# A change to a kernel

A Trainium2 kernel in Tile for eight cores. Each change is traced through the code before it is run; then its result is given, and at the end why.

## The inputs

From the reference program:

~~~python
kernel_name = 'mk_xattn_ffn_d2_seqx_r4_b75a77'
~~~

The reference program's inputs, by name, type and shape, before any split over the cores:

~~~text
x: bfloat16 [16, 256, 256]
ctx_1024: bfloat16 [16, 256, 256]
L0_ffn_gate_w: bfloat16 [256, 8]
L0_ffn_gate_b: bfloat16 [8]
L0_ffn_w1: bfloat16 [8, 256, 1024]
L0_ffn_b1: bfloat16 [8, 1024]
L0_ffn_w2: bfloat16 [8, 1024, 256]
L0_ffn_b2: bfloat16 [8, 256]
L1_xattn_w_q: bfloat16 [256, 256]
L1_xattn_w_kv: bfloat16 [512, 256]
L1_xattn_w_out: bfloat16 [256, 256]
L1_xattn_b_out: bfloat16 [256]
L1_ffn_w1: bfloat16 [1024, 256]
L1_ffn_b1: bfloat16 [1024]
L1_ffn_w2: bfloat16 [256, 1024]
L1_ffn_b2: bfloat16 [256]
~~~

## The kernel

This version passes the check below.

~~~python
import ml_dtypes
import numpy as np
from concourse import mybir
F32 = mybir.dt.float32
BF16 = mybir.dt.bfloat16
U32 = mybir.dt.uint32
F16 = mybir.dt.float16
ACTF = mybir.ActivationFunctionType
OP = mybir.AluOpType
AX = mybir.AxisListType
H, DK, D, E, FF, HID = 16, 16, 256, 8, 1024, 1024
EPS = 1e-5
def input_shard_spec():
    every = ("core_a", "core_b", "hbm")
    return {"x": (every, None, None), "ctx_1024": (every, None, None)}
def kernel(tc, ins, outs):
    nc = tc.nc
    V, S, G, T = nc.vector, nc.scalar, nc.gpsimd, nc.tensor
    out = outs[0]
    from contextlib import ExitStack
    with ExitStack() as stack, ExitStack() as stack2:
        cpool = stack.enter_context(tc.tile_pool(name="consts", bufs=1))
        wk = stack.enter_context(tc.tile_pool(name="work", bufs=2))
        ps = stack.enter_context(tc.psum_pool(name="psum", bufs=1))
        def const(shape, dt, name):
            return cpool.tile(shape, dt, name=name)
        xf = ins["x"][:, :, :].flatten_outer_dims()
        cf = ins["ctx_1024"][:, :, :].flatten_outer_dims()
        xsb = const([128, 4, D], BF16, "xsb")
        csb = const([128, 4, D], BF16, "csb")
        ctxT = const([128, 2, 512], BF16, "ctxT")
        wqT = const([128, 2, D], BF16, "wqT")
        wkvT = const([128, 2, 2 * D], BF16, "wkvT")
        woT = const([128, 2, D], BF16, "woT")
        w1fT = const([128, 2, HID], BF16, "w1fT")
        w2fT = const([128, 8, D], BF16, "w2fT")
        b1T = const([128, 1, 64], BF16, "b1T")
        par = (np.arange(128) // 16) % 2
        cst = np.concatenate([np.stack([1.0 - par, par], 1), np.tile(np.arange(8.0), (128, 1)),
                              np.full((128, 4), -0.5)], 1).astype(np.float32)
        cst_t = nc.inline_tensor(cst, name="c_misc")
        ident_t = nc.inline_tensor(np.eye(128).astype(ml_dtypes.bfloat16), name="c_ident")
        heads = np.arange(128) // 16
        same_t = nc.inline_tensor(np.concatenate([heads[:, None] == np.arange(8)[None], heads[:, None] == heads[None]],
                                                 1).astype(ml_dtypes.bfloat16), name="c_heads")
        same = const([128, 136], BF16, "same")
        cm = const([128, 14], F32, "cm")
        pmask, iota8, mhalf = cm[:, 0:2], cm[:, 2:10], cm[:, 10:14]
        identb = const([128, 128], BF16, "identb")
        gw = const([128, 2, E], BF16, "gw")
        gb = const([128, E], BF16, "gb")
        b2e = const([E, D], BF16, "b2e")
        bo = const([128, D], BF16, "bo")
        b2f = const([128, D], BF16, "b2f")
        b1f = const([128, HID], BF16, "b1f")
        w1_sb = [const([128, 2, FF], BF16, f"w1_{e}") for e in range(E)]
        w2_sb = [const([128, 8, D], BF16, f"w2_{e}") for e in range(E)]
        v0 = const([128, 4, H, 17], BF16, "v0")
        v1 = const([128, 4, H, 17], BF16, "v1")
        zero = const([128, 512], BF16, "zero")
        junk = const([128, 1], F32, "junk")
        ones = const([128, 512], BF16, "ones")
        def load_expert(e):
            nc.sync.dma_start(out=w1_sb[e][:], in_=ins["L0_ffn_w1"][e, :, :].rearrange("(c p) f -> p c f", p=128))
            nc.sync.dma_start(out=w2_sb[e][:], in_=ins["L0_ffn_w2"][e, :, :].rearrange("(c p) d -> p c d", p=128))
        def load_rows(q, dst, src, hb):
            q.dma_start(out=dst[:, 2 * hb:2 * hb + 2, :],
                        in_=src[hb * 256:(hb + 1) * 256, :].rearrange("(b p) d -> p b d", p=128))
        G.memset(bo[:], 0.0)
        G.memset(b1f[:], 0.0)
        load_rows(nc.sync, xsb, xf, 0)
        nc.sync.dma_start_transpose(out=ctxT[:], in_=cf)
        nc.scalar.dma_start(out=cm[:], in_=cst_t[:])
        nc.scalar.dma_start(out=identb[:], in_=ident_t[:])
        load_rows(nc.scalar, csb, cf, 0)
        load_rows(nc.scalar, xsb, xf, 1)
        load_rows(nc.scalar, csb, cf, 1)
        nc.sync.dma_start_transpose(out=wkvT[:], in_=ins["L1_xattn_w_kv"][:, :])
        nc.sync.dma_start_transpose(out=wqT[:], in_=ins["L1_xattn_w_q"][:, :])
        nc.scalar.dma_start(out=gw[:], in_=ins["L0_ffn_gate_w"][:, :].rearrange("(c p) e -> p c e", p=128))
        nc.scalar.dma_start(out=gb[:], in_=ins["L0_ffn_gate_b"][:].partition_broadcast(128))
        nc.sync.dma_start_transpose(out=b1T[:], in_=ins["L0_ffn_b1"][:, :].rearrange("e (c p) -> (e c) p", p=128))
        load_expert(0)
        load_expert(1)
        nc.sync.dma_start(out=same[:], in_=same_t[:])
        nc.sync.dma_start(out=b2e[:], in_=ins["L0_ffn_b2"][:, :])
        nc.sync.dma_start(out=bo[0:1, :], in_=ins["L1_xattn_b_out"][:].unsqueeze(0))
        nc.sync.dma_start(out=b2f[:], in_=ins["L1_ffn_b2"][:].partition_broadcast(128))
        nc.sync.dma_start(out=b1f[0:1, :], in_=ins["L1_ffn_b1"][:].unsqueeze(0))
        for e in range(2, E):
            load_expert(e)
        nc.sync.dma_start_transpose(out=woT[:], in_=ins["L1_xattn_w_out"][:, :])
        nc.sync.dma_start_transpose(out=w1fT[:], in_=ins["L1_ffn_w1"][:, :])
        nc.sync.dma_start_transpose(out=w2fT[:], in_=ins["L1_ffn_w2"][:, :])
        x1 = const([128, 4, D], F32, "x1")
        acc = const([128, 4, D], F32, "acc")
        x3 = x1
        send = [const([128, n, D], BF16, f"send{i}") for i, n in enumerate((2, 1, 1))]
        k1T = const([128, 2, 512], BF16, "k1T")
        w2q = const([128, 8, D], BF16, "w2q")
        bqh = const([128, D], F16, "bqh")
        b1c = const([128, 64], F32, "b1c")
        def mm(shape, dt=F32):
            return ps.tile(shape, dt, name="mm", tag="mm", bufs=2)
        def layernorm(src, nb, dst):
            st = wk.tile([128, nb, 6], F32, name="st", tag="st")
            mv = wk.tile([128, nb, 2], F32, name="mv", tag="mv")
            for i in range(nb):
                V.bn_stats(out=st[:, i, :], in_=src[:, i, :])
                V.bn_aggr(out=mv[:, i, :], in_=st[:, i, :])
            rs = wk.tile([128, nb], F32, name="rs", tag="rs")
            G.tensor_scalar(out=rs[:], in0=mv[:, :, 1], scalar1=EPS, scalar2=None, op0=OP.add)
            G.tensor_tensor(out=rs[:], in0=rs[:], in1=mhalf[:, :nb], op=OP.pow)
            for i in range(nb):
                V.tensor_scalar(out=dst[:, i, :], in0=src[:, i, :], scalar1=mv[:, i, 0:1], scalar2=rs[:, i:i + 1],
                                op0=OP.subtract, op1=OP.mult)
        def transposes(src, nb):
            t = mm([128, 1024], BF16)
            for c in range(2):
                for i in range(nb):
                    o = (c * nb + i) * 128
                    T.transpose(t[:, o:o + 128], src[:, i, c * 128:(c + 1) * 128], identb[:])
            return t[:, :2 * nb * 128].rearrange("p (c n) -> p c n", c=2)
        def masked(psrc, qm):
            for c in range(2):
                for k in range(2):
                    V.tensor_scalar(out=qm[c][:, k, :], in0=psrc[:, c, :], scalar1=pmask[:, k:k + 1],
                                    scalar2=None, op0=OP.mult)
        def warm(func):
            S.activation(out=junk[:], in_=pmask[:, 0:1], func=func)
        def qtiles(nq):
            return [wk.tile([128, 2, nq], BF16, name=f"qm{c}", tag=f"qm{c}") for c in range(2)]
        def quant43(src, dst, n, relu, X):
            u = wk.tile([128, n], F32, name="fq_u", tag="fqu")
            s = wk.tile([128, n], F32, name="fq_s", tag="fqs")
            q = wk.tile([128, n], BF16, name="fq_q", tag="fqq")
            mag = src
            if not relu:
                V.scalar_tensor_tensor(out=u[:], in0=src, scalar=-1.0, in1=src, op0=OP.mult, op1=OP.max)
                mag = u[:]
            V.tensor_scalar(out=u[:], in0=mag, scalar1=2.0 ** -6, scalar2=2.0 ** 20, op0=OP.max, op1=OP.mult)
            if relu:
                V.scalar_tensor_tensor(out=s[:], in0=src, scalar=0.0, in1=u[:], op0=OP.max, op1=OP.add)
            else:
                V.tensor_tensor(out=s[:], in0=src, in1=u[:], op=OP.add)
            X.tensor_tensor(out=q[:], in0=s[:], in1=u[:], op=OP.subtract)
            X.tensor_scalar(out=dst, in0=q[:], scalar1=2.0 ** 120, scalar2=2.0 ** -120, op0=OP.mult, op1=OP.mult)
        def attention(qm, kT, vaug, b0, nb, avs):
            nq = nb * 128
            kc, vb = (b0 // 2) * 256, (b0 // 2) * 2
            units = [(c, rp, kb) for c in range(2) for rp in range(2) for kb in range(2)]
            exs = {}
            def qk(u):
                c, rp, kb = units[u]
                sc = ps.tile([128, 2, 512], F32, name="sc", tag="sc", bufs=2)
                for j in range(2):
                    r = (2 * rp + j) * 32
                    T.matmul(sc[:, j, :2 * nq], lhsT=kT[r:r + 32, c, kc + kb * 128:kc + kb * 128 + 128],
                             rhs=qm[c][r:r + 32, :, :], start=True, stop=True)
                ex = wk.tile([128, 2, 512], BF16, name="ex", tag="ex", bufs=3)
                S.activation(out=ex[:, :, :2 * nq], in_=sc[:, :, :2 * nq], func=ACTF.Exp, scale=0.25)
                exs[u] = ex
            def av(u):
                c, rp, kb = units[u]
                ex = exs.pop(u)
                if u == 0:
                    for i in range(nb):
                        avs.append(ps.tile([128, H * 17], F32, name=f"av{i}", tag="av", bufs=2))
                for j in range(2):
                    for par in range(2):
                        h = c * 8 + (2 * rp + j) * 2 + par
                        for i in range(nb):
                            T.matmul(avs[i][:, h * 17:(h + 1) * 17],
                                     lhsT=ex[:, j, par * nq + i * 128:par * nq + (i + 1) * 128],
                                     rhs=vaug[:, vb + kb, h, :], start=(u == 0 and j == 0 and par == 0),
                                     stop=(u == 7 and j == 1 and par == 1), skip_group_check=True)
            return [(lambda u=u: qk(u), lambda u=u: av(u)) for u in range(8)]
        def safe_attention(qm, kT, vaug, b0, nb, avs):
            kc, vb = (b0 // 2) * 256, (b0 // 2) * 2
            def head(h):
                c, r = h // 8, (h % 8) // 2 * 32
                if h == 0:
                    for i in range(nb):
                        avs.append(ps.tile([128, H * 17], F32, name=f"sav{i}", tag="av", bufs=2))
                for i in range(nb):
                    sc = mm([128, 256])
                    T.matmul(sc[:], lhsT=qm[c][r:r + 32, h % 2, i * 128:(i + 1) * 128], rhs=kT[r:r + 32, c, kc:kc + 256],
                             start=True, stop=True)
                    nm = wk.tile([128, 1], F32, name="nm", tag="nm")
                    V.reduce_max(out=nm[:], in_=sc[:], axis=AX.X)
                    V.tensor_scalar(out=nm[:], in0=nm[:], scalar1=-0.25, scalar2=None, op0=OP.mult)
                    pr = wk.tile([128, 256], BF16, name="pr", tag="pr")
                    S.activation(out=pr[:], in_=sc[:], func=ACTF.Exp, scale=0.25, bias=nm[:])
                    t = ps.tile([128, 2, 128], BF16, name="spt", tag="sc", bufs=2)
                    for kb in range(2):
                        T.transpose(t[:, kb, :], pr[:, kb * 128:(kb + 1) * 128], identb[:])
                    pT = wk.tile([128, 2, 128], BF16, name="pT", tag="pT")
                    V.tensor_copy(out=pT[:], in_=t[:])
                    for kb in range(2):
                        T.matmul(avs[i][:, h * 17:(h + 1) * 17], lhsT=pT[:, kb, :], rhs=vaug[:, vb + kb, h, :],
                                 start=(h == 0 and kb == 0), stop=(h == H - 1 and kb == 1), skip_group_check=True)
            return [lambda h=h: head(h) for h in range(H)]
        def normalize(avs, dsts):
            rcs = []
            for av in avs:
                a = av[:].rearrange("p (h d) -> p h d", d=17)
                rcs.append(wk.tile([128, H, 1], F32, name="rc", tag="rc"))
                V.reciprocal(out=rcs[-1][:], in_=a[:, :, 16:17])
            for av, rc, dst in zip(avs, rcs, dsts):
                a = av[:].rearrange("p (h d) -> p h d", d=17)
                V.tensor_tensor(out=dst, in0=a[:, :, 0:16], in1=rc[:].to_broadcast([128, H, 16]), op=OP.mult)
        def attn0(g, attention=attention):
            b0, nb = 2 * g, 2
            xn = wk.tile([128, nb, D], BF16, name="xn", tag="xn")
            layernorm(xsb[:, b0:b0 + nb, :], nb, xn)
            qm = qtiles(nb * 128)
            avs = []
            def begin():
                masked(transposes(xn, nb), qm)
            def end():
                nrm = [wk.tile([128, H, 16], F32, name="nrm", tag="nrm") for _ in range(nb)]
                normalize(avs, [n[:] for n in nrm])
                for i in range(nb):
                    V.tensor_tensor(out=x1[:, b0 + i, :], in0=nrm[i][:].rearrange("p h d -> p (h d)"),
                                    in1=xsb[:, b0 + i, :], op=OP.add)
            return [begin], attention(qm, ctxT, v0, b0, nb, avs), [end]
        def prep_kv():
            def kstep(oc):
                p = ps.tile([128, 2, 512], F32, name="kp", tag="sc", bufs=2)[:, 0, :]
                for c in range(2):
                    T.matmul(p, lhsT=wkvT[:, c, oc * 128:(oc + 1) * 128], rhs=ctxT[:, c, :],
                             start=(c == 0), stop=(c == 1))
                S.activation(out=k1T[:, oc, :], in_=p, func=ACTF.Copy)
            def vstep(b):
                p = mm([128, D])
                for c in range(2):
                    T.matmul(p[:], lhsT=ctxT[:, c, b * 128:(b + 1) * 128], rhs=wkvT[:, c, D:],
                             start=(c == 0), stop=(c == 1))
                V.tensor_copy(out=v1[:, b, :, 0:16], in_=p[:].rearrange("p (h d) -> p h d", h=H))
            return [lambda: kstep(0), lambda: kstep(1)] + [lambda b=b: vstep(b) for b in range(4)]
        def prep_ffn():
            def small():
                V.tensor_copy(out=bqh[:], in_=b2f[:])
            def wstep(k):
                quant43(w2fT[:, 2 * k:2 * k + 2, :].rearrange("p j n -> p (j n)"),
                        w2q[:, 2 * k:2 * k + 2, :].rearrange("p j n -> p (j n)"), 512, False, (V, G)[k % 2])
            return [small] + [lambda k=k: wstep(k) for k in range(4)]
        def route(b0, nb):
            st = {}
            nq = nb * 128
            w = wk.tile([128, nb, E], F32, name="wr", tag="wr")
            xT = wk.tile([128, 2, nq], BF16, name="xT", tag="xT")
            def ln():
                xnf = wk.tile([128, nb, D], F32, name="xnf", tag="xnf", bufs=1)
                layernorm(x1[:, b0:b0 + nb, :], nb, xnf)
                st["hi"] = hi = wk.tile([128, nb, D], BF16, name="hi", tag="xn")
                st["lo"] = lo = wk.tile([128, nb, D], BF16, name="lo", tag="lo", bufs=1)
                V.tensor_copy(out=hi[:], in_=xnf[:])
                V.tensor_tensor(out=lo[:], in0=xnf[:], in1=hi[:], op=OP.subtract)
            def thi():
                V.tensor_copy(out=xT[:], in_=transposes(st["hi"], nb))
            def tlo():
                st["xTl"] = xTl = wk.tile([128, 2, nq], BF16, name="xTl", tag="xTl", bufs=1)
                V.tensor_copy(out=xTl[:], in_=transposes(st["lo"], nb))
            def logits():
                lgp = mm([128, nb, E])
                for i in range(nb):
                    k = 0
                    for src in (xT, st["xTl"]):
                        for c in range(2):
                            T.matmul(lgp[:, i, :], lhsT=src[:, c, i * 128:(i + 1) * 128], rhs=gw[:, c, :],
                                     start=(k == 0), stop=(k == 3))
                            k += 1
                lg = wk.tile([128, nb, E], F32, name="lg", tag="lg")
                V.tensor_tensor(out=lg[:], in0=lgp[:], in1=gb[:].unsqueeze(1).to_broadcast([128, nb, E]), op=OP.add)
                m1 = wk.tile([128, nb, 8], F32, name="m1", tag="m1")
                i1 = wk.tile([128, nb, 8], U32, name="i1", tag="i1")
                fi = wk.tile([128, nb, 2], F32, name="fi", tag="fi")
                oh = wk.tile([128, nb, E], F32, name="oh", tag="oh")
                for i in range(nb):
                    V.max(out=m1[:, i, :], in_=lg[:, i, :])
                    V.max_index(out=i1[:, i, :], in_max=m1[:, i, :], in_values=lg[:, i, :])
                V.tensor_copy(out=fi[:], in_=i1[:, :, 0:2])
                dd = wk.tile([128, nb], F32, name="dd", tag="dd")
                V.tensor_tensor(out=dd[:], in0=m1[:, :, 1], in1=m1[:, :, 0], op=OP.subtract)
                st["dd"], st["fi"], st["oh"] = dd, fi, oh
            def weights():
                dd, fi, oh = st["dd"], st["fi"], st["oh"]
                th = wk.tile([128, nb], F32, name="th", tag="th")
                S.activation(out=th[:], in_=dd[:], func=ACTF.Tanh, scale=0.5)
                w1c = wk.tile([128, nb], F32, name="w1c", tag="w1c")
                w2c = wk.tile([128, nb], F32, name="w2c", tag="w2c")
                V.tensor_scalar(out=w1c[:], in0=th[:], scalar1=-0.5, scalar2=0.5, op0=OP.mult, op1=OP.add)
                V.tensor_scalar(out=w2c[:], in0=th[:], scalar1=0.5, scalar2=0.5, op0=OP.mult, op1=OP.add)
                for i in range(nb):
                    V.tensor_scalar(out=oh[:, i, :], in0=iota8, scalar1=fi[:, i, 0:1], scalar2=w1c[:, i:i + 1],
                                    op0=OP.is_equal, op1=OP.mult)
                    V.tensor_scalar(out=w[:, i, :], in0=iota8, scalar1=fi[:, i, 1:2], scalar2=w2c[:, i:i + 1],
                                    op0=OP.is_equal, op1=OP.mult)
                V.tensor_tensor(out=w[:], in0=w[:], in1=oh[:], op=OP.add)
                st["wb"] = wb = wk.tile([128, nb, E], BF16, name="wb", tag="wb")
                V.tensor_copy(out=wb[:], in_=w[:])
            def bias():
                t = mm([128, 1024], BF16)
                for i in range(nb):
                    T.transpose(t[:E, i * 128:(i + 1) * 128], st["wb"][:, i, :], identb[:])
                st["wT"] = wT = wk.tile([E, nq], BF16, name="wT", tag="wT")
                V.tensor_copy(out=wT[:], in_=t[:E, :nq])
            def bias2():
                p = mm([128, nb, D])
                for i in range(nb):
                    T.matmul(p[:, i, :], lhsT=st["wT"][:, i * 128:(i + 1) * 128], rhs=b2e[:], start=True, stop=True)
                V.tensor_tensor(out=acc[:, b0:b0 + nb, :], in0=p[:], in1=acc[:, b0:b0 + nb, :], op=OP.add)
            return xT, w, [ln, thi, tlo, logits, weights], [bias, bias2]
        def moe(b0, nb, xT, w):
            nq = nb * 128
            hs = {}
            def stage1(e, t):
                if t == 0:
                    hs[e] = wk.tile([128, 8, nq], BF16, name="hT", tag="hT")
                p = ps.tile([128, 4, nq], F32, name="hp", tag="sc", bufs=2)
                for j in range(4):
                    fc = t * 4 + j
                    for c in range(2):
                        T.matmul(p[:, j, :], lhsT=w1_sb[e][:, c, fc * 128:(fc + 1) * 128], rhs=xT[:, c, :],
                                 start=(c == 0), stop=(c == 1))
                for j in range(4):
                    fc = t * 4 + j
                    S.activation(out=hs[e][:, fc, :], in_=p[:, j, :], func=ACTF.Gelu,
                                 bias=b1c[:, e * 8 + fc:e * 8 + fc + 1])
            def stage2(e, i):
                p = mm([128, D])
                for fc in range(8):
                    T.matmul(p[:], lhsT=hs[e][:, fc, i * 128:(i + 1) * 128], rhs=w2_sb[e][:, fc, :],
                             start=(fc == 0), stop=(fc == 7))
                V.scalar_tensor_tensor(out=acc[:, b0 + i, :], in0=p[:], scalar=w[:, i, e:e + 1],
                                       in1=(acc if e else x1)[:, b0 + i, :], op0=OP.mult, op1=OP.add)
            steps = []
            for e in range(E):
                for t in range(2):
                    steps.append(lambda e=e, t=t: stage1(e, t))
                    if e and (e < E - 1 or nb == 1):
                        if t < nb:
                            steps.append(lambda e=e, t=t: stage2(e - 1, t))
                    elif e and t:
                        steps.append(lambda e=e: stage2(e - 1, 0))
            steps.append(lambda: stage2(E - 1, 0))
            for e in (E - 2, E - 1):
                for i in range(1, nb):
                    steps.append(lambda e=e, i=i: stage2(e, i))
            return steps
        def attn1(b0, nb, attention=attention):
            nq = nb * 128
            qm = qtiles(nq)
            st = {}
            avs = []
            def ln():
                st["xn"] = xn = wk.tile([128, nb, D], BF16, name="xn2", tag="xn")
                layernorm(acc[:, b0:b0 + nb, :], nb, xn)
            def tr():
                st["xT"] = xT = wk.tile([128, 2, nq], BF16, name="x2T", tag="x2T", bufs=1)
                V.tensor_copy(out=xT[:], in_=transposes(st["xn"], nb))
            def q():
                p = mm([128, 2, nq])
                for oc in range(2):
                    for c in range(2):
                        T.matmul(p[:, oc, :], lhsT=wqT[:, c, oc * 128:(oc + 1) * 128], rhs=st["xT"][:, c, :],
                                 start=(c == 0), stop=(c == 1))
                masked(p[:], qm)
            def nrm():
                st["o"] = o = wk.tile([128, nb, D], BF16, name="o", tag="o")
                normalize(avs, [o[:, i, :].rearrange("p (h d) -> p h d", h=H) for i in range(nb)])
            def otr():
                st["oT"] = oT = wk.tile([128, 2, nq], BF16, name="oT", tag="oT", bufs=1)
                V.tensor_copy(out=oT[:], in_=transposes(st["o"], nb))
            def oproj():
                pp = mm([128, nb, D])
                for i in range(nb):
                    for c in range(2):
                        T.matmul(pp[:, i, :], lhsT=st["oT"][:, c, i * 128:(i + 1) * 128], rhs=woT[:, c, :],
                                 start=(c == 0), stop=False)
                    T.matmul(pp[:, i, :], lhsT=ones[:, :128], rhs=bo[:], start=False, stop=True)
                V.tensor_tensor(out=x3[:, b0:b0 + nb, :], in0=pp[:], in1=acc[:, b0:b0 + nb, :], op=OP.add)
            return [ln, tr, q], attention(qm, k1T, v1, b0, nb, avs), [nrm, otr, oproj]
        def ffn1(b0, nb, qeng, early=False):
            nq = nb * 128
            st = {}
            def ln():
                st["xn"] = xn = wk.tile([128, nb, D], BF16, name="xn3", tag="xn")
                layernorm(x3[:, b0:b0 + nb, :], nb, xn)
            def tr():
                st["xT"] = xT = wk.tile([128, 2, nq], BF16, name="x3T", tag="x3T", bufs=1)
                V.tensor_copy(out=xT[:], in_=transposes(st["xn"], nb))
            def up(t):
                if t == 0:
                    st["hq"] = wk.tile([128, 8, nq], BF16, name="hq", tag="hq")
                n = 512 // nq
                p = mm([128, n, nq])
                for j in range(n):
                    fc = t * n + j
                    for c in range(2):
                        T.matmul(p[:, j, :], lhsT=w1fT[:, c, fc * 128:(fc + 1) * 128], rhs=st["xT"][:, c, :],
                                 start=(c == 0), stop=False)
                    T.matmul(p[:, j, :], lhsT=b1f[:, fc * 128:(fc + 1) * 128], rhs=ones[:, :nq], start=False, stop=True)
                quant43(p[:].rearrange("p j n -> p (j n)"),
                        st["hq"][:, t * n:(t + 1) * n, :].rearrange("p j n -> p (j n)"), 512, True, qeng(t))
            def bias8():
                st["p8"] = [ps.tile([128, 4, nq], F32, name="p8", tag="sc", bufs=2) for _ in range(2)]
                for fc in range(8):
                    T.matmul(st["p8"][fc // 4][:, fc % 4, :], lhsT=b1f[:, fc * 128:(fc + 1) * 128], rhs=ones[:, :nq], start=(fc % 4 == 0),
                             stop=False, skip_group_check=True)
            def up8(t):
                if t == 0:
                    st["hq"] = wk.tile([128, 8, nq], BF16, name="hq", tag="hq")
                p = st["p8"][t]
                for fc in range(4 * t, 4 * t + 4):
                    for c in range(2):
                        T.matmul(p[:, fc % 4, :], lhsT=w1fT[:, c, fc * 128:(fc + 1) * 128], rhs=st["xT"][:, c, :],
                                 start=False, stop=(fc % 4 == 3 and c == 1), skip_group_check=True)
                quant43(p[:].rearrange("p j n -> p (j n)"),
                        st["hq"][:, 4 * t:4 * t + 4, :].rearrange("p j n -> p (j n)"), 512, True, qeng(t))
            def down(i):
                p = mm([128, D])
                for fc in range(8):
                    T.matmul(p[:], lhsT=st["hq"][:, fc, i * 128:(i + 1) * 128], rhs=w2q[:, fc, :],
                             start=(fc == 0), stop=(fc == 7))
                y = wk.tile([128, D], F16, name="y", tag="y")
                V.tensor_tensor(out=y[:], in0=p[:], in1=bqh[:], op=OP.add)
                V.tensor_tensor(out=send[max(b0 - 1, 0)][:, i, :], in0=y[:], in1=x3[:, b0 + i, :], op=OP.add)
            return [ln, tr], ([bias8] + [lambda t=t: up8(t) for t in range(2)] if early else
                              [lambda t=t: up(t) for t in range(nq // 64)]), [lambda i=i: down(i) for i in range(nb)]
        def run(steps):
            for f in steps:
                f()
        def place(main, at):
            for k, f in enumerate(main):
                for h in at.pop(k, []):
                    h()
                f()
            for k in sorted(at):
                run(at[k])
        def pipe(units, ahead=2):
            steps = [u[0] for u in units[:ahead]]
            for k, u in enumerate(units):
                if k + ahead < len(units):
                    steps.append(units[k + ahead][0])
                steps.append(u[1])
            return steps
        gstat = const([128, 3], BF16, "gstat")
        gvf = const([128, 16], BF16, "gvf")
        gall = const([128, 8, 16], BF16, "gall")
        gint = const([128, 1], mybir.dt.int32, "gint")
        def guard():
            st = {}
            def squares(j):
                st[j] = sq = wk.tile([128, 2, 512], BF16, name="sq", tag="ex", bufs=3)
                G.tensor_tensor(out=sq[:], in0=(ctxT, k1T)[j][:], in1=(ctxT, k1T)[j][:], op=OP.mult)
            def norms(j, c):
                if j == 0 and c == 0:
                    st["n"] = wk.tile([8, 4], F32, name="gn", tag="gn", bufs=1)
                p = mm([8, 512])
                T.matmul(p[:], lhsT=same[:, 0:8], rhs=st[j][:, c, :], start=True, stop=True)
                V.reduce_max(out=st["n"][:, 2 * j + c:2 * j + c + 1], in_=p[:], axis=AX.X)
            def gram():
                p = mm([128, 2, 128])
                for oc in range(2):
                    for c in range(2):
                        T.matmul(p[:, oc, :], lhsT=wqT[:, c, oc * 128:(oc + 1) * 128],
                                 rhs=wqT[:, c, oc * 128:(oc + 1) * 128], start=(c == 0), stop=(c == 1))
                st["g"] = gm = wk.tile([128, 2, 128], BF16, name="gm", tag="gm", bufs=1)
                for oc in range(2):
                    V.tensor_tensor(out=gm[:, oc, :], in0=p[:, oc, :], in1=same[:, 8:136], op=OP.mult)
            def gram2():
                p = mm([128, 2, 128])
                for oc in range(2):
                    T.matmul(p[:, oc, :], lhsT=st["g"][:, oc, :], rhs=st["g"][:, oc, :], start=True, stop=True)
                ab = wk.tile([128, 2, 128], F32, name="gab", tag="gab", bufs=1)
                V.tensor_copy(out=ab[:], in_=p[:])
                V.scalar_tensor_tensor(out=ab[:], in0=ab[:], scalar=-1.0, in1=ab[:], op0=OP.mult, op1=OP.max)
                r = wk.tile([128, 2], F32, name="gr", tag="gr", bufs=1)
                V.reduce_sum(out=r[:], in_=ab[:], axis=AX.X)
                V.tensor_tensor(out=gstat[:, 0:1], in0=r[:, 0:1], in1=r[:, 1:2], op=OP.max)
            def rows():
                n = st["n"][:].rearrange("p (j c) -> p j c", c=2)
                V.tensor_tensor(out=gstat[0:8, 1:3], in0=n[:, :, 0], in1=n[:, :, 1], op=OP.max)
                p = mm([1, 3, 128])
                for j in range(3):
                    T.matmul(p[:, j, :], lhsT=gstat[:, j:j + 1], rhs=identb[:], start=True, stop=True)
                m = wk.tile([1, 3], F32, name="gm3", tag="gm3", bufs=1)
                V.reduce_max(out=m[:], in_=p[:], axis=AX.X)
                V.tensor_tensor(out=m[:, 0:1], in0=m[:, 0:1], in1=m[:, 2:3], op=OP.mult)
                V.tensor_tensor(out=m[:, 0:1], in0=m[:, 0:1], in1=m[:, 2:3], op=OP.mult)
                V.tensor_scalar(out=m[:, 0:1], in0=m[:, 0:1], scalar1=9e4, scalar2=None, op0=OP.is_le)
                V.tensor_scalar(out=m[:, 1:2], in0=m[:, 1:2], scalar1=300.0, scalar2=m[:, 0:1], op0=OP.is_le,
                                op1=OP.mult)
                st["v"] = v = wk.tile([1, 16], BF16, name="gv", tag="gv", bufs=1)
                V.tensor_scalar(out=v[:], in0=m[:, 1:2].to_broadcast([1, 16]), scalar1=-1.0, scalar2=1.0, op0=OP.mult,
                                op1=OP.add)
            def spread():
                p = mm([128, 16])
                T.matmul(p[:], lhsT=ones[0:1, 0:128], rhs=st["v"][:], start=True, stop=True)
                V.tensor_copy(out=gvf[:], in_=p[:])
                with tc.collective(replica_groups=[list(range(8))], shared_outs=[gall[:]], sems=1) as g:
                    inc = g.remote_dma_broadcast_einops(gall[:], gvf[:], remote_sem=g.sems[0], repeat="R p f -> S p R f")
                    g.wait_inc(g.sems[0], inc, acquire=[gall[:]])
            def flag():
                m = wk.tile([128, 1], F32, name="gf", tag="gf", bufs=1)
                V.reduce_max(out=m[:], in_=gall[:].rearrange("p r f -> p (r f)"), axis=AX.X)
                V.tensor_copy(out=gint[:], in_=m[:])
            return ([lambda: squares(0), lambda: squares(1), gram] + [lambda c=c: norms(0, c) for c in range(2)] + [gram2]
                    + [lambda c=c: norms(1, c) for c in range(2)] + [rows, spread, flag])
        def redo():
            for g in range(2):
                a, m, e = attn0(g, safe_attention)
                run(a + m + e)
                xT, w, ra, rb = route(2 * g, 2)
                run(ra + moe(2 * g, 2, xT, w) + rb)
                a, m, e = attn1(2 * g, 2, safe_attention)
                run(a + m + e)
                for b0, nb in ([(0, 2)], [(2, 1), (3, 1)])[g]:
                    a, u, d = ffn1(b0, nb, lambda t: V)
                    run(a + u + d)
            with tc.collective(replica_groups=[list(range(8))], shared_outs=[e[:] for e in every], sems=3) as cc:
                for k in range(3):
                    gather(cc, k)
        pieces = [(0, 2), (2, 1), (3, 1)]
        every = [const([128, 8, nb, D], BF16, f"every{b0}") for b0, nb in pieces]
        of = out[:, :, :].flatten_outer_dims().rearrange("(r b p) d -> p r b d", p=128, b=4)
        def gather(cc, k):
            b0, nb = pieces[k]
            inc = cc.remote_dma_broadcast_einops(every[k][:].rearrange("p r b d -> p r (b d)"),
                                                 send[k][:].rearrange("p b d -> p (b d)"), remote_sem=cc.sems[k],
                                                 repeat="R p f -> S p R f")
            cc.wait_inc(cc.sems[k], inc, acquire=[every[k][:]])
            for i in range(nb):
                for h in range(2):
                    q = nc.scalar if k == 2 and h else nc.sync
                    q.dma_start(out=of[:, 4 * h:4 * h + 4, b0 + i], in_=every[k][:, 4 * h:4 * h + 4, i])
        def start():
            V.memset(zero[:], 0.0)
            V.memset(ones[:], 1.0)
            G.memset(gstat[:], 0.0)
            G.memset(v0[:, :, :, 16:17], 1.0)
            p = mm([128, 512])
            for _ in range(9):
                T.matmul(p[:], lhsT=zero[:, 0:128], rhs=zero[:], start=True, stop=True)
        def vcopy(g):
            c4 = csb[:, 2 * g:2 * g + 2, :].rearrange("p b (h d) -> p b h d", h=H)
            if g == 0:
                S.activation(out=v0[:, 0:2, :, 0:16], in_=c4, func=ACTF.Copy)
            else:
                G.tensor_copy(out=v0[:, 2:4, :, 0:16], in_=c4)
        with tc.manual_schedule(engines={mybir.EngineType.PE, mybir.EngineType.Activation,
                                         mybir.EngineType.Pool}):
            with tc.manual_schedule(engines={mybir.EngineType.DVE}):
                start()
                kv = prep_kv()
                run(kv[:2])
                a0b, a0m, a0e = attn0(0)
                vcopy(0)
                run(a0b)
                a1b, a1m, a1e = attn0(1)
                vcopy(1)
                G.memset(v1[:, :, :, 16:17], 1.0)
                xT0, w0, r0a, r0b = route(0, 2)
                place(pipe(a0m + a1m), {
                    2: kv[2:4], 8: a1b, 18: a0e, 20: r0a[:1], 30: r0a[1:2]})
            warm(ACTF.Gelu)
            V.tensor_copy(out=b1c[:], in_=b1T[:, 0, :])
            run(a1e)
            xT1, w1_, r1a, r1b = route(2, 2)
            pf = prep_ffn()
            gd = guard()
            gd[0]()
            gd[1]()
            m0 = moe(0, 2, xT0, w0)
            m1 = moe(2, 2, xT1, w1_)
            place(m0, {1: r0a[2:3], 2: r0a[3:4], 3: r0a[4:], 5: r1a[:1], 7: r0b[:1], 8: r0b[1:], 9: r1a[1:2], 10: r1a[2:3], 11: r1a[3:4], 12: r1a[4:],
                       17: r1b[:1], 19: kv[4:5], 21: kv[5:],
                       13: pf[:1], 14: pf[1:2], 16: pf[2:3], 18: pf[3:4], 20: pf[4:5], 22: gd[2:3], 23: gd[3:4], 24: gd[4:5],
                       25: gd[5:6], 26: gd[6:7], 27: gd[7:8], 28: gd[8:9], 29: gd[9:10]})
            q0b, q0m, q0e = attn1(0, 2)
            f0a, f0u, f0d = ffn1(0, 2, lambda t: (V, G)[t % 2])
            q0b[0]()
            cc = stack2.enter_context(tc.collective(replica_groups=[list(range(8))], shared_outs=[e[:] for e in every],
                                                    sems=3))
            t = [attn1(b, 1) for b in (2, 3)]
            m1[0]()
            aq = pipe(q0m)
            place(m1[1:], {5: q0b[1:2], 7: q0b[2:3], 8: [r1b[1], lambda: warm(ACTF.Exp)] + aq[:2], 9: aq[2:] + q0e[:1], 11: q0e[1:2],
                           13: q0e[2:3] + f0a[:1], 16: f0a[1:2], 17: f0u[:1], 18: f0u[1:2], 20: f0u[2:3], 21: f0u[3:4],
                           len(m1) - 3: [lambda: warm(ACTF.Exp), t[0][0][0]]})
            f = [ffn1(2, 1, lambda t: V), ffn1(3, 1, lambda t: (G, V)[t], True)]
            run(f0d[:1])
            t[0][0][1]()
            run(f0d[1:])
            t[0][0][2]()
            t[1][0][0]()
            gather(cc, 0)
            place(pipe(t[0][1] + t[1][1]), {
                6: t[1][0][1:2], 8: t[1][0][2:3], 18: t[0][2][:1], 21: t[0][2][1:2], 23: t[0][2][2:3] + f[0][0][:1],
                29: f[0][0][1:2], 31: f[0][1][:1]})
            dp = ps.tile([128, 128], F32, name="dp", tag="av", bufs=2)
            def dummy(n):
                for _ in range(n):
                    T.matmul(dp[:], lhsT=zero[:, 0:128], rhs=zero[:, 0:128], start=True, stop=True)
            with tc.high_priority():
                t[1][2][0]()
            f[1][1][0]()
            with tc.high_priority():
                t[1][2][1]()
            dummy(4)
            with tc.high_priority():
                t[1][2][2]()
                f[1][0][0]()
            run(f[0][1][1:])
            dummy(12)
            with tc.high_priority():
                f[1][0][1]()
                dummy(4)
                run(f[1][1][1:])
            run(f[0][2])
            gather(cc, 1)
            dummy(12)
            with tc.high_priority():
                run(f[1][2])
            gather(cc, 2)
            stack2.close()
            gd[10]()
        with tc.If(nc.values_load(gint[0:1, 0:1], min_val=0, max_val=1)):
            redo()
~~~

## The check

Each version is built for the chip and then run in the instruction-level simulator with its race detector on. The run must end, and the outputs must be finite and agree with the reference within bounds. A version can fail by a data race, a semaphore race, a deadlock, NaN or inf, wrong values, a read of memory that it has not written, or a refusal by the build. The simulator fills memory that was never written with NaN and refuses most reads of bytes that still belong to an earlier tile. Tile gives a tile its slot at its first write; tiles of one tag take their slots in the order in which the code first writes them, while other ready work may be reordered; a deadlock over slots is found when the kernel is built.

## Change 1, to the kernel above

~~~diff
--- before.py
+++ after.py
@@ -59,6 +59,7 @@
         v1 = const([128, 4, H, 17], BF16, "v1")
         zero = const([128, 512], BF16, "zero")
         junk = const([128, 1], F32, "junk")
+        low = const([128, 1], F32, "low")
         ones = const([128, 512], BF16, "ones")
         def load_expert(e):
             nc.sync.dma_start(out=w1_sb[e][:], in_=ins["L0_ffn_w1"][e, :, :].rearrange("(c p) f -> p c f", p=128))
@@ -129,22 +130,30 @@
         def warm(func):
             S.activation(out=junk[:], in_=pmask[:, 0:1], func=func)
         def qtiles(nq):
-            return [wk.tile([128, 2, nq], BF16, name=f"qm{c}", tag=f"qm{c}") for c in range(2)]
+            return [wk.tile([128, 2, nq], BF16, name=f"qm{c}", tag=f"qm{c}", bufs=3) for c in range(2)]
         def quant43(src, dst, n, relu, X):
-            u = wk.tile([128, n], F32, name="fq_u", tag="fqu")
-            s = wk.tile([128, n], F32, name="fq_s", tag="fqs")
+            u = wk.tile([128, n], F32, name="fq_u", tag="fqu", bufs=3)
+            s = wk.tile([128, n], F32, name="fq_s", tag="fqs", bufs=3)
             q = wk.tile([128, n], BF16, name="fq_q", tag="fqq")
+            if X is S:
+                S.activation(out=u[:], in_=src, func=ACTF.Relu, scale=2.0 ** 20, bias=low[:])
+                V.scalar_tensor_tensor(out=s[:], in0=u[:], scalar=2.0 ** 14, in1=src, op0=OP.add, op1=OP.add)
+                V.scalar_tensor_tensor(out=q[:], in0=s[:], scalar=2.0 ** 14, in1=u[:], op0=OP.subtract,
+                                       op1=OP.subtract)
+                V.tensor_scalar(out=dst, in0=q[:], scalar1=0.0, scalar2=2.0 ** 120, op0=OP.max, op1=OP.mult)
+                return
             mag = src
             if not relu:
                 V.scalar_tensor_tensor(out=u[:], in0=src, scalar=-1.0, in1=src, op0=OP.mult, op1=OP.max)
                 mag = u[:]
             V.tensor_scalar(out=u[:], in0=mag, scalar1=2.0 ** -6, scalar2=2.0 ** 20, op0=OP.max, op1=OP.mult)
+            V.tensor_tensor(out=s[:], in0=src, in1=u[:], op=OP.add)
+            X.tensor_tensor(out=q[:], in0=s[:], in1=u[:], op=OP.subtract)
             if relu:
-                V.scalar_tensor_tensor(out=s[:], in0=src, scalar=0.0, in1=u[:], op0=OP.max, op1=OP.add)
+                X.tensor_scalar(out=dst, in0=q[:], scalar1=0.0, scalar2=2.0 ** 120, op0=OP.max, op1=OP.mult)
             else:
-                V.tensor_tensor(out=s[:], in0=src, in1=u[:], op=OP.add)
-            X.tensor_tensor(out=q[:], in0=s[:], in1=u[:], op=OP.subtract)
-            X.tensor_scalar(out=dst, in0=q[:], scalar1=2.0 ** 120, scalar2=2.0 ** -120, op0=OP.mult, op1=OP.mult)
+                X.tensor_scalar(out=q[:], in0=q[:], scalar1=2.0 ** 120, scalar2=2.0 ** -115, op0=OP.mult, op1=OP.mult)
+                X.tensor_scalar(out=dst, in0=q[:], scalar1=2.0 ** -115, scalar2=None, op0=OP.mult)
         def attention(qm, kT, vaug, b0, nb, avs):
             nq = nb * 128
             kc, vb = (b0 // 2) * 256, (b0 // 2) * 2
@@ -425,15 +434,17 @@
                     T.matmul(p[:], lhsT=st["hq"][:, fc, i * 128:(i + 1) * 128], rhs=w2q[:, fc, :],
                              start=(fc == 0), stop=(fc == 7))
                 y = wk.tile([128, D], F16, name="y", tag="y")
-                V.tensor_tensor(out=y[:], in0=p[:], in1=bqh[:], op=OP.add)
+                V.scalar_tensor_tensor(out=y[:], in0=p[:], scalar=2.0 ** -10, in1=bqh[:], op0=OP.mult, op1=OP.add)
                 V.tensor_tensor(out=send[max(b0 - 1, 0)][:, i, :], in0=y[:], in1=x3[:, b0 + i, :], op=OP.add)
             return [ln, tr], ([bias8] + [lambda t=t: up8(t) for t in range(2)] if early else
                               [lambda t=t: up(t) for t in range(nq // 64)]), [lambda i=i: down(i) for i in range(nb)]
         def run(steps):
             for f in steps:
                 f()
-        def place(main, at):
+        def place(main, at, first=0):
             for k, f in enumerate(main):
+                if k < first:
+                    continue
                 for h in at.pop(k, []):
                     h()
                 f()
@@ -453,14 +464,19 @@
         def guard():
             st = {}
             def squares(j):
-                st[j] = sq = wk.tile([128, 2, 512], BF16, name="sq", tag="ex", bufs=3)
-                G.tensor_tensor(out=sq[:], in0=(ctxT, k1T)[j][:], in1=(ctxT, k1T)[j][:], op=OP.mult)
-            def norms(j, c):
-                if j == 0 and c == 0:
-                    st["n"] = wk.tile([8, 4], F32, name="gn", tag="gn", bufs=1)
+                st[j] = sq = wk.tile([128, 1024], BF16, name="sq", tag="ex", bufs=3)
+                k = (csb, k1T)[j][:].rearrange("p a b -> p (a b)")
+                G.tensor_tensor(out=sq[:], in0=k, in1=k, op=OP.mult)
+            def norms0():
+                n = wk.tile([128, 64], F32, name="gn0", tag="gn0", bufs=1)
+                V.reduce_sum(out=n[:], in_=st[0][:].rearrange("p (h d) -> p h d", d=16), axis=AX.X)
+                V.reduce_max(out=gstat[:, 1:2], in_=n[:], axis=AX.X)
+            def norms1(c):
+                if c == 0:
+                    st["n"] = wk.tile([8, 2], F32, name="gn", tag="gn", bufs=1)
                 p = mm([8, 512])
-                T.matmul(p[:], lhsT=same[:, 0:8], rhs=st[j][:, c, :], start=True, stop=True)
-                V.reduce_max(out=st["n"][:, 2 * j + c:2 * j + c + 1], in_=p[:], axis=AX.X)
+                T.matmul(p[:], lhsT=same[:, 0:8], rhs=st[1][:, c * 512:(c + 1) * 512], start=True, stop=True)
+                V.reduce_max(out=st["n"][:, c:c + 1], in_=p[:], axis=AX.X)
             def gram():
                 p = mm([128, 2, 128])
                 for oc in range(2):
@@ -481,8 +497,7 @@
                 V.reduce_sum(out=r[:], in_=ab[:], axis=AX.X)
                 V.tensor_tensor(out=gstat[:, 0:1], in0=r[:, 0:1], in1=r[:, 1:2], op=OP.max)
             def rows():
-                n = st["n"][:].rearrange("p (j c) -> p j c", c=2)
-                V.tensor_tensor(out=gstat[0:8, 1:3], in0=n[:, :, 0], in1=n[:, :, 1], op=OP.max)
+                V.reduce_max(out=gstat[0:8, 2:3], in_=st["n"][:], axis=AX.X)
                 p = mm([1, 3, 128])
                 for j in range(3):
                     T.matmul(p[:, j, :], lhsT=gstat[:, j:j + 1], rhs=identb[:], start=True, stop=True)
@@ -500,15 +515,14 @@
                 p = mm([128, 16])
                 T.matmul(p[:], lhsT=ones[0:1, 0:128], rhs=st["v"][:], start=True, stop=True)
                 V.tensor_copy(out=gvf[:], in_=p[:])
-                with tc.collective(replica_groups=[list(range(8))], shared_outs=[gall[:]], sems=1) as g:
-                    inc = g.remote_dma_broadcast_einops(gall[:], gvf[:], remote_sem=g.sems[0], repeat="R p f -> S p R f")
-                    g.wait_inc(g.sems[0], inc, acquire=[gall[:]])
+                inc = cc.remote_dma_broadcast_einops(gall[:], gvf[:], remote_sem=cc.sems[3], repeat="R p f -> S p R f")
+                cc.wait_inc(cc.sems[3], inc, acquire=[gall[:]])
             def flag():
                 m = wk.tile([128, 1], F32, name="gf", tag="gf", bufs=1)
                 V.reduce_max(out=m[:], in_=gall[:].rearrange("p r f -> p (r f)"), axis=AX.X)
                 V.tensor_copy(out=gint[:], in_=m[:])
-            return ([lambda: squares(0), lambda: squares(1), gram] + [lambda c=c: norms(0, c) for c in range(2)] + [gram2]
-                    + [lambda c=c: norms(1, c) for c in range(2)] + [rows, spread, flag])
+            return [lambda: squares(0), lambda: squares(1), norms0, gram, gram2, lambda: norms1(0), lambda: norms1(1), rows,
+                    spread, flag]
         def redo():
             for g in range(2):
                 a, m, e = attn0(g, safe_attention)
@@ -539,6 +553,7 @@
         def start():
             V.memset(zero[:], 0.0)
             V.memset(ones[:], 1.0)
+            G.memset(low[:], -2.0 ** 14)
             G.memset(gstat[:], 0.0)
             G.memset(v0[:, :, :, 16:17], 1.0)
             p = mm([128, 512])
@@ -575,57 +590,49 @@
             gd[1]()
             m0 = moe(0, 2, xT0, w0)
             m1 = moe(2, 2, xT1, w1_)
-            place(m0, {1: r0a[2:3], 2: r0a[3:4], 3: r0a[4:], 5: r1a[:1], 7: r0b[:1], 8: r0b[1:], 9: r1a[1:2], 10: r1a[2:3], 11: r1a[3:4], 12: r1a[4:],
-                       17: r1b[:1], 19: kv[4:5], 21: kv[5:],
-                       13: pf[:1], 14: pf[1:2], 16: pf[2:3], 18: pf[3:4], 20: pf[4:5], 22: gd[2:3], 23: gd[3:4], 24: gd[4:5],
-                       25: gd[5:6], 26: gd[6:7], 27: gd[7:8], 28: gd[8:9], 29: gd[9:10]})
+            place(m0, {1: r0a[2:3], 2: r0a[3:4], 3: r0a[4:], 5: r1a[:1], 7: r0b[:1], 8: r0b[1:], 9: r1a[1:2],
+                       10: r1a[2:3], 11: r1a[3:4], 12: r1a[4:], 17: r1b[:1], 19: kv[4:5], 21: kv[5:],
+                       13: pf[:1], 14: pf[1:2], 16: pf[2:3], 18: pf[3:4], 20: pf[4:5], 22: gd[2:3], 25: gd[3:4],
+                       28: gd[4:5]})
             q0b, q0m, q0e = attn1(0, 2)
             f0a, f0u, f0d = ffn1(0, 2, lambda t: (V, G)[t % 2])
+            t = [attn1(b, 1) for b in (2, 3)]
+            f = [ffn1(2, 1, lambda t: G), ffn1(3, 1, lambda t: S, True)]
             q0b[0]()
-            cc = stack2.enter_context(tc.collective(replica_groups=[list(range(8))], shared_outs=[e[:] for e in every],
-                                                    sems=3))
-            t = [attn1(b, 1) for b in (2, 3)]
+            cc = stack2.enter_context(tc.collective(replica_groups=[list(range(8))], shared_outs=[e[:] for e in every + [gall]],
+                                                    sems=4))
             m1[0]()
-            aq = pipe(q0m)
-            place(m1[1:], {5: q0b[1:2], 7: q0b[2:3], 8: [r1b[1], lambda: warm(ACTF.Exp)] + aq[:2], 9: aq[2:] + q0e[:1], 11: q0e[1:2],
-                           13: q0e[2:3] + f0a[:1], 16: f0a[1:2], 17: f0u[:1], 18: f0u[1:2], 20: f0u[2:3], 21: f0u[3:4],
-                           len(m1) - 3: [lambda: warm(ACTF.Exp), t[0][0][0]]})
-            f = [ffn1(2, 1, lambda t: V), ffn1(3, 1, lambda t: (G, V)[t], True)]
-            run(f0d[:1])
-            t[0][0][1]()
-            run(f0d[1:])
-            t[0][0][2]()
+            n = len(m1) - 1
+            units = pipe(q0m + t[0][1] + t[1][1])
+            place(m1[1:], {5: q0b[1:2], 7: q0b[2:3], 8: [r1b[1]], 11: gd[5:6], 14: gd[6:7], 17: gd[7:8], 22: gd[8:9],
+                           n - 3: [lambda: warm(ACTF.Exp)] + units[:2], n - 2: t[0][0][:1]})
             t[1][0][0]()
-            gather(cc, 0)
-            place(pipe(t[0][1] + t[1][1]), {
-                6: t[1][0][1:2], 8: t[1][0][2:3], 18: t[0][2][:1], 21: t[0][2][1:2], 23: t[0][2][2:3] + f[0][0][:1],
-                29: f[0][0][1:2], 31: f[0][1][:1]})
+            place(units, {8: t[0][0][1:2], 10: t[0][0][2:3], 12: t[1][0][1:2], 14: t[1][0][2:3],
+                          18: q0e[:1], 22: q0e[1:2], 24: q0e[2:3] + f0a[:1], 34: t[0][2][:1], 35: f0a[1:2], 36: f0u[:1],
+                          38: t[0][2][1:2], 40: t[0][2][2:3] + f[0][0][:1]}, 2)
             dp = ps.tile([128, 128], F32, name="dp", tag="av", bufs=2)
             def dummy(n):
                 for _ in range(n):
                     T.matmul(dp[:], lhsT=zero[:, 0:128], rhs=zero[:, 0:128], start=True, stop=True)
-            with tc.high_priority():
-                t[1][2][0]()
+            t[1][2][0]()
             f[1][1][0]()
-            with tc.high_priority():
-                t[1][2][1]()
-            dummy(4)
-            with tc.high_priority():
-                t[1][2][2]()
-                f[1][0][0]()
-            run(f[0][1][1:])
-            dummy(12)
-            with tc.high_priority():
-                f[1][0][1]()
-                dummy(4)
-                run(f[1][1][1:])
+            f0u[1]()
+            t[1][2][1]()
+            f[0][0][1]()
+            t[1][2][2]()
+            f[1][0][0]()
+            run(f0u[2:])
+            f[0][1][0]()
+            f[1][0][1]()
+            run(f[1][1][1:])
+            f[0][1][1]()
+            run(f0d)
+            gather(cc, 0)
             run(f[0][2])
             gather(cc, 1)
-            dummy(12)
-            with tc.high_priority():
-                run(f[1][2])
+            run(f[1][2])
             gather(cc, 2)
             stack2.close()
-            gd[10]()
+            gd[9]()
         with tc.If(nc.values_load(gint[0:1, 0:1], min_val=0, max_val=1)):
             redo()
~~~

### Trace

1. Hunks in order.
   - `low` [128,1] F32 is a new constant.
   - `qtiles` tags `qm0`/`qm1` go to 3 bufs; `fqu` and `fqs` go to 3; `fqq` stays at 2.
   - `quant43` gets an `X is S` branch. Its outputs now carry scale 2^120 (relu) or 2^-110 (weights).
   - `down` multiplies by 2^-10.
   - `place` gets `first`.
   - `guard`: `squares(0)` reads `csb`; `norms0`, `norms1` and `rows` are reshaped; `spread` uses `cc.sems[3]`; the list has 10 entries.
   - `start` fills `low`.
   - The tail is reordered. The q0, t0 and t1 attentions share one `pipe`. The collective has 4 semaphores and adds `gall`. The ffn1 steps of the three pieces are interleaved, on tags `x3T`, `hq`, `mm`, `xn`, `av`.

2. Scales. Weights: q·2^120·2^-115 = 32q, then ·2^-115 gives q·2^-110. Activations: q·2^120. The product is 2^10, undone by `scalar=2.0 ** -10`. The smallest nonzero q is 2^-9 (u at least 2^14, fp32 ulp 2^-9), so a weight is at least 2^-119, a normal bf16. For relu, q overflows at 256, the same limit that the old ·2^120·2^-120 had. For negative src, u is 2^14, q is negative, and `scalar1=0.0 ... op0=OP.max` gives 0. The scales agree.

3. The S branch. u = Relu(src·2^20 − 2^14). The Trainium skill says scale and bias are applied as one single-rounding multiply-add. For src ≥ 2^-6 the difference is a multiple of the ulp of src·2^20, so it is exact. u + 2^14 restores max(src·2^20, 2^14), and (s − 2^14) − u is exact too. For the bias, who writes `low`? `G.memset(low[:], -2.0 ** 14)` in `start`, ahead of any use. ScalarE and VectorE may both read the PSUM source, and each VectorE instruction has at most one PSUM input. No fault.

4. Guard. `norms0` reduces [128,1024] as 64 groups of 16 into `gstat[:, 1:2]`, which `G.memset(gstat[:], 0.0)` precedes. `norms1(c)` slices columns c·512 of k1T's squares, as before. `rows` reads `st["n"]` after both columns are written (steps 11 and 14; `rows` at 17). `spread` runs at 22, after `cc` is entered; semaphore 3 is used by it alone, and `gather` uses 0 to 2. `flag` is `gd[9]`, the last entry. The `ex` slots of the two `sq` tiles are done with by steps 22 and 14, before `units[:2]`. Indices fit.

5. m1 has 32 steps, so n = 31. `n - 3` = 28 precedes stage2(7,0), with every stage1 (tag `sc`) already issued, so qk0 and qk1 take the two `sc` slots. `n - 2` = 29 follows stage2(7,0), so acc block 2 is final for t0's layernorm. `t[1][0][0]()` follows the whole list, so block 3 is final too.

6. `units` has 48 steps: qk(k+2) at 2+2k, av(k) at 3+2k up to k = 21, then two last avs. q0's last av, k = 7, is step 17; its `nrm` runs before 18; t0's first av, k = 8, is step 19. So the two `av` slots are free in time. t0's last av is step 33, its `nrm` is at 34, and t1's first av is 35. `dp` is never written now, so it takes no slot.
   - `qm`: five tiles on 3 slots outside `redo()`; t0 and t1 reuse attn0's slots.
   - `x2T`, one slot: t0's copy at 8, its `q` at 10, t1's copy at 12. This works.
   - `xn`, two slots: t1's tile replaces q0's (read at m1 step 5); f0's at 24 replaces t0's (read at 8); f[0]'s at 40 replaces t1's (read at 12). This works.

7. `x3T`: `wk.tile([128, 2, nq], BF16, name="x3T", tag="x3T", bufs=1)` is not touched. Outside `redo()`, three tiles share that slot: A (f0, first written at units step 35), B (`f[0][0][1]()`), C (`f[1][0][1]()`). Readers of A are all of `f0u`; the last is in `run(f0u[2:])`, after B's copy in the code. Does that stop? B's copy is on VectorE, whose manual schedule closed with the inner `with`. PE in between has B's transposes, t1's `oproj`, then the f0u matmuls; none reads B. B's transposes hold one `mm` slot; the other serves `oproj`, f0u[2] and f0u[3] in turn from the free pool. So A is released and B is written: a delay only.

8. C against B. f[0] has nq = 128, hence nq // 64 = 2 `up` steps, each reading B as `rhs=st["xT"][:, c, :]`. The new order is:
   - `f[0][1][0]()`: up(0), reads B;
   - `f[1][0][1]()`: PE transposes, then the VectorE copy that first writes C;
   - `run(f[1][1][1:])`: up8(0) and up8(1), PE matmuls reading C;
   - `f[0][1][1]()`: up(1), PE matmuls reading B.

   C's copy needs the only slot, which B gives up when its last accessor, up(1), is done. up(1) stands on PE behind the up8 matmuls, which need C. The PE order is the code's: `tc.manual_schedule(engines={mybir.EngineType.PE, ...})` encloses all of this. The cycle is C's copy → release of B → up(1) → up8 → C's copy. Before the change `run(f[0][1][1:])` preceded `f[1][0][1]()`, so B was finished first.

9. Could PSUM or another tag break the cycle? The transposes of C hold one `mm` slot, and one remains for up(1), but slots do not alter the PE order. No second `x3T` slot exists. The finding stands.

10. `hq`, 2 slots: f0, f[0], then f[1]'s in up8(0), which must wait for `run(f0d)`, later on PE. There the waiter is `V.tensor_scalar(out=dst...)`, and nothing on PE before f0d reads f[1]'s `hq`. The `fqu`/`fqs` slots let up(1)'s PSUM tile drain, and f0d could proceed. That is a wait, not a cycle.

11. Weighing. Arithmetic, guard, `av`, `qm` and `hq` hold. The one-slot `x3T` cycle depends on no timing: it follows from the fixed PE order and is met when slots are assigned at the build. Expected: a deadlock over the `x3T` slot.

Verdict before the run: it deadlocks (chance of passing: 5 in 100).

### Result

The version deadlocked.

~~~text
concourse.bass_interp.DeadlockException: Deadlock detected!
Tile x3T_2029 (needed by I-2033, InstTensorCopy from kernel.py::402) is waiting for a slot of tag 'x3T' (without tag= or offset=, a tile's tag is its name) of pool 'work' (bufs=1); all of that tag's slots are held by x3T_1961.
If the tiles on a line above must be live at the same time, raise bufs= for their tag or give some of them another tag.
Core 0, ins I-2035, InstMatmult from kernel.py::427 deadlocked waiting for instruction I-2033, InstTensorCopy from kernel.py::402 to complete in instruction I-2035
Core 0, ins I-2036, InstMatmult from kernel.py::427 deadlocked waiting for instruction I-2033, InstTensorCopy from kernel.py::402 to complete in instruction I-2036
Core 0, ins I-2036, InstMatmult from kernel.py::427 deadlocked waiting for instruction I-2035, InstMatmult from kernel.py::427 to start in instruction I-2036
Core 0, ins I-2037, InstMatmult from kernel.py::427 deadlocked waiting for instruction I-2036, InstMatmult from kernel.py::427 to start in instruction I-2037
Core 0, ins I-2039, InstMatmult from kernel.py::427 deadlocked waiting for instruction I-2036, Ins
~~~

## Trying a fix

Step 8 found it. `x3T_2029`, wanted by copy I-2033 (line 402), is C; `x3T_1961` is B; I-2035 to I-2037 (line 427) are the `up8` matmuls ahead of B's last reader on PE. The message is cut after I-2039. B's second `up` must precede C's `tr`; reordering needs no further slot.

~~~diff
--- before.py
+++ after.py
@@ -624,7 +624,7 @@
             run(f0u[2:])
             f[0][1][0]()
+            f[0][1][1]()
             f[1][0][1]()
             run(f[1][1][1:])
-            f[0][1][1]()
             run(f0d)
             gather(cc, 0)
~~~

B's last matmuls now stand on PE ahead of C's transposes and the `up8` matmuls, so C's copy waits only for earlier work. `hq` remains the risk: f[1]'s write waits for `f0d`, but the PE matmuls before `f0d` do not read it, and both `fqq` tiles it holds up are the last ones needed. No buffer grows. A hidden fault in the scaled quantizer or the shared collective is possible but looks unlikely. Chance of passing: 84 in 100.

The patched version passed the check.

The run confirms that calling `f[0][1][1]()` ahead of `f[1][0][1]()` cures the fault for the check; the patched version was not run on a chip. It gives up a little of the new interleaving: both `up8` steps of `f[1]` now follow the last `up`. A second `x3T` slot is another place to mend, untested. The forecast's "the last ones needed" holds only outside `redo()`, whose `quant43` calls take further `fqq` tiles.

## Why change 1 failed

The deciding rule is that a slot passes on only after the old tile's last access, while PE keeps the code's order. That a tile takes its slot at its first write stands under the check, the message names the holder that it waits for, and the order comes from the outer `tc.manual_schedule`. The kernel before the change also had `bufs=1`, but ran `run(f[0][1][1:])` ahead of `f[1][0][1]()`, so the old tile was done with before the new one was needed.

On a chip. The build stops while the instructions are being ordered, so no program exists and nothing reaches a chip.

The trace in hindsight. The trace's forecast was right, and step 8 decided it; the link through `up` follows from the code.

Step 2 has a false number: "The smallest nonzero q is 2^-9". For a negative weight with magnitude at most 2^-6, s falls below 2^14, where fp32 spacing is 2^-10. The smallest nonzero magnitude is therefore 2^-10, and the weight 2^-120, not "2^-119". That is still a normal bf16, so the scales hold. Step 1 lists `av` among the tags of the ffn1 steps, but those steps make no `av` tile; `bias8` takes its tiles from `sc`. Nothing later rests on that.

The patched version keeps the shared two-slot `hq` tag and passes, which agrees with step 10's view of it as a wait, though in a slightly different order. No second fault showed.

To carry over. When steps of several pieces are interleaved on an engine with a fixed order, check each single-slot tag they share: the old tile's last access on that engine must stand ahead of every instruction there that needs the new tile. With more slots the same holds between a tile and the later one that takes its slot.
